# A change to a kernel

A Trainium2 kernel in raw Bass. Each change is traced through the code before it is run; then its result is given, and at the end why.

## The inputs

From the reference program:

~~~python
kernel_name = 'mk_flamingo_gated_d1_seqx_r2_8cf811'
~~~

The reference program's inputs, by name, type and shape:

~~~text
x: float32 [2, 2048, 512]
ctx_1024: float32 [2, 77, 512]
mask_BxS_ff1: float32 [2, 2048]
mask_BxS2_ik0: int32 [2, 77]
g_xattn: float32 [1]
g_ffn: float32 [1]
L0_xattn_Ws: float32 [512, 512]
L0_xattn_W: float32 [512, 512]
L0_xattn_w: float32 [512, 1]
L0_xattn_b: float32 [1, 512]
L0_xattn_Wcw: float32 [1, 512]
L0_xattn_bcw: float32 [1]
L0_xattn_Wcb: float32 [1, 512]
L0_xattn_bcb: float32 [1]
L0_ffn_clip_x: float32 [1]
L0_ffn_clip_down: float32 [1]
L0_ffn_w_gate: float32 [1408, 512]
L0_ffn_w_up: float32 [1408, 512]
L0_ffn_w_down: float32 [512, 1408]
~~~

## The kernel

This version passes the check below. Parts that the changes do not touch are left out, as marked.

~~~python
import concourse.bass as bass
from concourse import mybir
from contextlib import ExitStack
def flamingo_gated_block(nc, x, ctx_in, q_mask, g_xattn, g_ffn, Ws, W, w, b, Wcw, bcw, Wcb, bcb,
                         clip_x, clip_down, w_gate, w_up, w_down, out, h_spill):
    f32 = mybir.dt.float32
    bf16 = mybir.dt.bfloat16
    i32 = mybir.dt.int32
    i16 = mybir.dt.int16
    ALU = mybir.AluOpType
    ACT = mybir.ActivationFunctionType
    AX = mybir.AxisListType.X
    B, S, D = x.shape
    T = ctx_in.shape[1]
    I = w_gate.shape[0]
    P = 128
    TILES = B * S // P
    BT = S // P
    EC = D // P
# ... lines 20 to 24 left out
    NEG = -1e30
    PAD = -3e38
    EPS = 1e-5
    QMAX = 127.0
    MAGIC = 12582912.0
    XSLOT = 7
    STAGE = EC * T
    PIECES = 3 * STAGE
    PER_B, LAST = STAGE, 2 * STAGE
    WIDTH = (S, S - 512, 512)
    SLOT, NSLOT = 3 * S, 3
    UNITS = []
    for stage, sizes in enumerate(([3] * (STAGE // 3) + [STAGE % 3], [4] * (STAGE // 4), [12] * (STAGE // 12) + [4] * 2)):
        for n in sizes:
# ... lines 39 to 45 stand in the diff
    GB = -(-T // JT)
    assert S == Q4 * 512 and B == 2 and D == Q4 * P and T <= 32 * KG
    x_rows = x.rearrange("b s d -> (b s) d")
    out_rows = out.rearrange("b s d -> (b s) d")
    x_tiles = x_rows.rearrange("(t p) d -> p t d", p=P)
    stack = ExitStack()
    with stack:
        def sb(name, shape, dt=f32):
            return stack.enter_context(nc.sbuf_tensor(name, shape, dt))
        def sem(name):
            return stack.enter_context(nc.semaphore(name))
# ... lines 57 to 60 left out
        ring = big[:, 0:R0]
        F0 = R0 + EC * S
        xnT = big[:, R0:F0].rearrange("p (k c) -> p k c", k=EC)
        Z0 = F0 + 2 * S
        feat = big[:, F0:Z0].rearrange("p (s c) -> p s c", s=2)
# ... lines 66 to 68 left out
        ws_sb = big[:, Z0:Z0 + EC * D].rearrange("p (k e) -> p k e", k=EC)
# ... lines 70 to 77 left out
        def x_first(i):
            return early[:, i * D:(i + 1) * D] if i < FIT else late[:, (i - FIT) * D:(i - FIT + 1) * D]
        aux = sb("aux", [P, 7680])
        w_sb = aux[:, 0:2048].rearrange("p (k e) -> p k e", k=EC)
# ... lines 82 to 84 left out
        txtT = aux[:, 4096:4096 + EC * B * T].rearrange("p (k n) -> p k n", k=EC)
        wcb_bc = aux[:, 4736:4736 + 2 * EC * P].rearrange("p (c k m) -> p c k m", c=2, k=EC)
# ... lines 87 to 101 left out
        atxt = sb("atxt", [P, EC, B * T])
# ... lines 103 to 105 left out
        mask_last = sb("mask_last", [P, 1], i32)
        neg_last = sb("neg_last", [P, 1])
        rows16 = sb("rows16", [4 * EC, P])
        cols16 = sb("cols16", [P, 4, EC])
        wcol, bcol, cwcol = cols16[:, 0, :], cols16[:, 1, :], cols16[:, 2:4, :]
        scal = sb("scal", [P, 6])
        tg = sb("tg", [P, 2])
        sig = sb("sig", [P, 2])
        silu_warm = sb("silu_warm", [P, 2])
        maski = sb("maski", [P, KG, B], i32)
        negm = sb("negm", [P, KG, B])
        bn = sb("bn", [P, TILES, 6])
        mean = sb("mean", [P, TILES])
        var = sb("var", [P, TILES])
        rstd = sb("rstd", [P, TILES])
        ta = sb("ta", [P, TILES])
        tb = sb("tb", [P, TILES])
        mxn = sb("mxn", [P, TILES])
        mstd = sb("mstd", [P, TILES])
        smx = sb("smx", [P, Q4, Q4])
        block_sums = sb("block_sums", [P, 3, Q4])
        soft = sb("soft", [P, 3, TILES])
        num, den = soft[:, 0:2, :], soft[:, 2, :]
# ... lines 129 to 136 stand in the diff
        sgux = sb("sgux", [P, IC, 2])
        sd = sb("sd", [P, EC])
        hm = sb("hm", [P, RB * IC])
        ps = stack.enter_context(nc.psum_tensor("ps", [P, 8 * 512], f32))
        def bank(k):
            return ps[:, k * 512:(k + 1) * 512]
        def bankb(k):
            return bank(k).bitcast(bf16)
        LB = 7
        TB, FB, WB, AB, SOFTB = (3, 4), (5, 6), (7, 4), (2, 7, 7, 7), (3, 4, 3, 4)
        y_ready = sem("y_ready")
        out_stored = [sem(f"out_stored{k}") for k in range(3)]
        x_in = [sem(f"x_in{k}") for k in range(BT // 2)]
        xs_in = [sem(f"xs_in{k}") for k in range(4)]
        w_in = [sem(f"w_in{k}") for k in range(2)]
        ws_in = [sem(f"ws_in{k}") for k in range(2)]
        text_in = sem("text_in")
# ... lines 154 to 159 stand in the diff
        h_ready = sem("h_ready")
        h_stored = [sem(f"h_stored{k}") for k in range(SPILLED)]
        x1_ready = sem("x1_ready")
        scol_scaled = sem("scol_scaled")
        hq_ready = sem("hq_ready")
# ... lines 165 to 168 left out
        cols_ready = sem("cols_ready")
# ... lines 170 to 173 left out
        mask_in = sem("mask_in")
# ... lines 175 to 177 left out
        xn_transposed = sem("xn_transposed")
        projected = sem("projected")
        xnT_ready = sem("xnT_ready")
        feat_ready = sem("feat_ready")
        max_ready = sem("max_ready")
        sums_ready = sem("sums_ready")
        tanh_done = sem("tanh_done")
        shifted = sem("shifted")
        exp_done = sem("exp_done")
        soft_done = sem("soft_done")
# ... lines 188 to 200 left out
        wc_spread = sem("wc_spread")
        txt_transposed = sem("txt_transposed")
        txt_copied = sem("txt_copied")
        txt_projected = sem("txt_projected")
        atxt_ready = sem("atxt_ready")
# ... lines 206 to 210 left out
        soft_step = sem("soft_step")
# ... lines 212 to 214 left out
        mstd_step = sem("mstd_step")
# ... lines 216 to 228 left out
        def place(p):
            first, n, width = UNITS[UNIT_OF[p]]
            col = UNIT_OF[p] % NSLOT * SLOT + (p - first) * width
            return slice(col, col + width)
        def free_at(p):
            u = UNIT_OF[p]
            if u < NSLOT:
                return 0
            first, _, width = UNITS[u]
            before, n, old = UNITS[u - NSLOT]
            return before + min(n, -(-(p + 1 - first) * width // old))
# ... lines 240 to 248 stand in the diff
        FEATS, FEAT_AT = [], {}
        for ph in range(B * EC):
            turns = {3: (-17, -9, 2, 10), 5: (20, 30, 40, 50)}.get(ph, (10, 20, 30, 40))
            for part in range(Q4 if ph < EC + 2 else Q4 - 1):
                if ph:
                    for k in range(EC):
                        FEAT_AT[(ph - 1) * T + turns[part] + 2 * k] = len(FEATS), k
                FEATS.append((ph // EC, ph % EC, part, ph % 2, part * 512))
        for k in range(2):
            for i in range(EC):
                FEAT_AT[(B * EC - 1) * T + 10 + 12 * k + 2 * i] = len(FEATS), i
# ... lines 260 to 267 left out
        JOBS = [("gu", i) for i in range(IC)] + [("d", i) for i in range(EC)]
# ... lines 269 to 282 left out
        ROWQ = (Q4, Q4 - 1)
        MSTD_AT, SD_AT = 520, 530
        def store_out(sp, n):
            rb, j = order2[n // 4], n % 4
            sp.wait_ge(y_ready, n + 1)
            sp.dma_start(out_rows[(4 * rb + j) * P:(4 * rb + j + 1) * P, :], y[:, n % 3, :])\
              .then_inc(out_stored[n % 3], 16)
        @block.sync
        def _(sp):
# ... lines 292 to 298 stand in the diff
            def x_again(n):
                i = n % BT
                sp.dma_start(xs[:, i % 4, :], x_rows[(BT + i) * P:(BT + i + 1) * P, :]).then_inc(xs_in[i % 4], 16)
            def weight_in(job):
                kind, row = JOBS[job]
                if kind == "d":
                    sp.dma_start(wstage[:, :], w_down[row * P:(row + 1) * P, :]).then_inc(wt_in, 16)
                else:
                    sp.dma_start(wstage[:, 0:D], w_gate[row * P:(row + 1) * P, :]).then_inc(wt_in, 16)
                    sp.dma_start(wstage[:, D:2 * D], w_up[row * P:(row + 1) * P, :]).then_inc(wt_in, 16)
            for n in range(4):
                x_again(n)
            sp.wait_ge(crow_projected, 1)
            sp.wait_ge(txt_projected, EC)
            weight_in(0)
            for p in range(PIECES):
                if p in STATS_AT:
                    i = STATS_AT[p]
                    sp.wait_ge(stats_ready, BT + i + 1)
                    x_again(i + 4)
                if p in MAX1_AT and MAX1_AT[p] + 4 < BT:
                    i = MAX1_AT[p]
                    sp.wait_ge(max_ready, i + 1)
                    sp.wait_ge(xn_transposed, BT + i + 1)
                    x_again(i + 4)
                if p in QUANT_AT and QUANT_AT[p][1] == 3 and QUANT_AT[p][0] + 1 < NJOB:
                    sp.wait_ge(wq_ready, QUANT_AT[p][0] + 1)
                    weight_in(QUANT_AT[p][0] + 1)
            sp.wait_ge(max_ready, BT)
            sp.wait_ge(xn_transposed, TILES)
# ... lines 329 to 350 left out
            for n in range(TILES):
# ... lines 352 to 358 left out
                if q >= 1 and k < SPILLED and j % 2 == 0:
# ... lines 360 to 363 left out
                    sp.dma_start(h_slots[:, slot2[k], cut, :], h_spill[k][:, cut, :]).then_inc(h_loaded[k], 16)
            for n in range(TILES - 2, TILES):
                store_out(sp, n)
            for s in range(3):
                sp.wait_ge(out_stored[s], 16 * len(range(s, TILES, 3)))
        @block.gpsimd
        def _(pool):
# ... lines 371 to 378 left out
            pool.wait_ge(cols_ready, 1)
            nc.gpsimd.tensor_copy(wslide[:, :, 31:32], wcol.unsqueeze(2)).then_inc(wslide_ready, 1)
            for c, src in enumerate((g_xattn, g_ffn, clip_x, clip_down, bcw, bcb)):
                pool.dma_start(scal[:, c:c + 1], src.partition_broadcast(P)).then_inc(scal_in, 16)
            for part in range(Q4):
                for k in range(KG):
                    n = min(32, T - 32 * k)
                    pool.dma_start(maski[32 * part:32 * part + n, k, :], q_mask[:, 32 * k:32 * k + n].rearrange("b g -> g b"),
                                   allow_slow_non_contiguous=True).then_inc(mask_in, 16)
            for j in range(JT):
                n = len(range(j, T, JT))
                pool.dma_start(mask_last[32 * j:32 * j + n, :], q_mask[1:2, j::JT].rearrange("b g -> g b"),
                               allow_slow_non_contiguous=True).then_inc(mask_in, 16)
        @block.scalar
        def _(act):
            act.dma_start(rows16[0:EC, :], w.rearrange("(k p) o -> k (p o)", p=P)).then_inc(cols_in, 16)
# ... lines 395 to 403 stand in the diff
                                     ACT.Identity).then_inc(xnT_ready, 1)
            def copy_feat_first(part):
# ... lines 406 to 428 stand in the diff
            def exp_scores(bt, c):
                act.wait_ge(shifted, Q4 * bt + c + 1)
                es = e_sb[:, c, 0:ROWQ[bt] * KG * 32]
                nc.scalar.activation(es, es, ACT.Exp).then_inc(exp_done, 1)
            for u in range(UNIT_OF[EARLY], len(UNITS)):
                first, n, width = UNITS[u]
                at = u % NSLOT * SLOT
                unit = ring[:, at:at + n * width]
                act.wait_ge(sums_ready, first + n - EARLY)
                nc.scalar.activation(unit, unit, ACT.Tanh).then_inc(tanh_done, 1)
                if u in EXP_AFTER:
                    exp_scores(*EXP_AFTER[u])
            act.wait_ge(shifted, Q4 * B + 1)
            nc.scalar.activation(e_last, e_last, ACT.Exp).then_inc(exp_done, 1)
            act.wait_ge(soft_done, 1)
            for c in range(2):
                last = nc.scalar.activation(gate_ws[:, c, :], num[:, c, :], ACT.Tanh, bias=scal[:, 4 + c:5 + c])
            last.then_inc(ws_ready, 1)
            act.wait_ge(gates_ready, 1)
            nc.scalar.activation(silu_warm[:, :], tg[:, :], ACT.Silu)
            act.wait_ge(alpha_ready, 1)
            def scale_x(n):
# ... lines 451 to 453 left out
                nc.scalar.activation(xu[:, n % 2, :], xt[:, n % 3, :], ACT.Identity, bias=beta[:, n:n + 1],
                                     scale=alpha[:, n:n + 1]).then_inc(xu_ready, 1)
# ... lines 456 to 483 left out
            def scale_h(q, j):
                if q >= SLOTS and j == 0:
                    act.wait_ge(h_loaded[q - SLOTS], 16 * NC)
                part = h_slots[:, slot2[q], :, j * P:(j + 1) * P]
                nc.scalar.activation(h_int[:, slot2[q], :, j, 0:P], part, ACT.Copy, scale=gmax[:, 3:4]).then_inc(hu_ready, 1)
            def residual(n):
# ... lines 490 to 494 left out
                nc.scalar.activation(x1[:, n % 4, :], xres[n % XSLOT], ACT.Identity, bias=resB[:, g:g + 1],
                                     scale=resA[:, g:g + 1]).then_inc(x1_ready, 1)
# ... lines 497 to 504 left out
        def _(dve):
            steps = [0]
            def link(ins):
                steps[0] += 1
                ins.then_inc(dve_step, 1)
                dve.wait_ge(dve_step, steps[0])
            v = nc.vector
            def move(dst, src):
                return v.tensor_scalar(dst, src, 1.0, None, ALU.mult)
            def chained(lead, ops):
                for k, op in enumerate(ops):
                    if lead + k:
# ... lines 517 to 541 stand in the diff
                dve.wait_ge(stats_ready, first + n)
                chained(STAT * turn, mean_rstd_ops(slice(first, first + n)))
            def normalise(buf, i, turn):
                dve.wait_ge(dve_chain, STAT * (turn + 1))
                v.tensor_scalar(buf, buf, mean[:, i:i + 1], rstd[:, i:i + 1], ALU.subtract, ALU.mult)\
# ... lines 547 to 550 left out
            v.memset(negm[:, :, :], PAD)
            v.memset(neg_last[:, :], PAD)
            dve.wait_ge(cols_transposed, 1)
            v.tensor_copy(cols16[:, :, :], bank(7)[:, 0:4 * EC].rearrange("p (c k) -> p c k", c=4))\
             .then_inc(cols_ready, 1)
            def first_stats(g0, g1, turn):
                for g in range(g0, g1):
                    dve.wait_ge(x_in[g], 32)
                    for i in (2 * g, 2 * g + 1):
                        stats_of(x_first(i), i)
                block_stats(2 * g0, 2 * (g1 - g0), turn)
                for i in range(2 * g0, 2 * g1):
                    normalise(x_first(i), i, turn)
            def text_bias(e):
                dve.wait_ge(txt_projected, e + 1)
# ... lines 566 to 589 stand in the diff
                if p < PER_B:
                    src, bt = feat[:, e % 2, :], 0
                elif p < LAST:
                    src, bt = feat[:, e % 2, 0:S - 512], 1
                else:
                    home, col = LAST_FEAT[e]
                    src, bt = feat[:, home, col:col + 512], 1
                if free_at(p):
                    dve.wait_ge(scored, free_at(p))
                v.tensor_scalar(ring[:, place(p)], src, atxt[:, e, bt * T + t:bt * T + t + 1], None,
                                ALU.add).then_inc(sums_ready, 1)
            def copy_xnT(i):
                dve.wait_ge(xn_transposed, BT + i + 1)
                dve.wait_ge(projected, Q4 * EC)
                v.tensor_copy(xnT[:, :, i * P:(i + 1) * P], bank(TB[i % 2]).rearrange("p (k c) -> p k c", k=EC))\
                 .then_inc(xnT_ready, 1)
            def copy_feat(n):
                _, _, _, home, col = FEATS[n]
                dve.wait_ge(projected, n + 1)
                move(feat[:, home, col:col + 512], bank(FB[n % 2])).then_inc(feat_ready, 1)
            def soft_rho(bt):
                dve.wait_ge(scored, PER_B * (bt + 1))
                for k in range(KG):
                    v.tensor_scalar(rho_sb[:, k, :], bank(k), negm[:, k, bt:bt + 1], None, ALU.add).then_inc(rho_copied, 1)
# ... lines 614 to 658 left out
            def quantise_weights(job, step):
# ... lines 660 to 662 left out
                part = width // parts
# ... lines 664 to 668 left out
                elif step == 1:
                    dve.wait_ge(wt_step, lead + 1)
                    v.tensor_scalar(wsc[:, 0:parts], wsc[:, 0:parts], 1.0 / QMAX, None, ALU.mult).then_inc(wt_step, 1)
                    dve.wait_ge(wt_step, lead + 2)
                    v.reciprocal(wsc[:, 2:2 + parts], wsc[:, 0:parts]).then_inc(wt_step, 1)
                elif step == 2:
                    dve.wait_ge(wt_step, lead + 3)
                    for c in range(parts):
                        row_part = wstage[:, c * part:(c + 1) * part]
                        last = v.tensor_scalar(row_part, row_part, wsc[:, 2 + c:3 + c], MAGIC, ALU.mult, ALU.add)
                    last.then_inc(wt_step, 1)
                else:
# ... lines 681 to 683 left out
                    v.tensor_scalar(wq_sb[:, 0:width], whole, MAGIC, QMAX, ALU.subtract, ALU.min).then_inc(wq_ready, 1)
                    if kind == "d":
                        move(sd[:, row:row + 1], wsc[:, 0:1])
                    else:
                        move(sgu[:, row, :], wsc[:, 0:2])
            def copy_weights(job):
                kind, row = JOBS[job]
                cols = slice(row * P, (row + 1) * P)
                dve.wait_ge(wq_transposed, job + 1)
                if kind == "d":
                    move(wd[:, 0:8, cols], bankb(WB[0]).rearrange("p (j c) -> p j c", j=8))
                    move(wd[:, 8:IC, cols], bankb(WB[1])[:, 0:(IC - 8) * P]
                         .rearrange("p (j c) -> p j c", j=IC - 8)).then_inc(wq_copied, 1)
# ... lines 697 to 702 stand in the diff
                    dve.wait_ge(crow_projected, 1)
                    v.tensor_copy(crow[:, :, :, 0:T], bank(TB[0])[:, 0:2 * B * T].rearrange("p (c b t) -> p c b t", c=2, b=B))\
                     .then_inc(crow_ready, 1)
                if p == later(CROW_AT) + 1:
                    dve.wait_ge(crow_ready, 1)
                    v.tensor_copy(crow_last[:, :, :, :], crow[:, :, 1, 0:JT * GB].rearrange("p n (g j) -> p n j g", j=JT))
                if p in MAX0_AT:
                    i = MAX0_AT[p]
                    row_max(x_first(i), i)
                if p in STATS_AT:
                    i = STATS_AT[p]
                    dve.wait_ge(xs_in[i % 4], 16 * (i // 4 + 1))
                    stats_of(xs[:, i % 4, :], BT + i)
# ... lines 716 to 722 stand in the diff
                    i = NORM_AT[p]
                    dve.wait_ge(xs_in[i % 4], 16 * (BT // 4 + i // 4 + 1))
                    normalise(xs[:, i % 4, :], BT + i, 3)
                if p in MAX1_AT:
                    i = MAX1_AT[p]
                    row_max(xs[:, i % 4, :], BT + i).then_inc(max_ready, 1)
                if p in FEAT_COPY_AT:
                    if FEATS[FEAT_COPY_AT[p]][2] == 0 and p > T:
                        dve.wait_ge(sums_ready, T * (p // T) - EARLY)
# ... lines 732 to 735 left out
                    quantise_weights(*QUANT_AT[p])
                if p in RHO_AT:
                    soft_rho(RHO_AT[p])
                if p in SHIFT_AT:
                    soft_shift(*SHIFT_AT[p])
# ... lines 741 to 754 stand in the diff
                if p == later(SD_AT + 1):
                    dve.wait_ge(sd_transposed, 1)
                    v.tensor_copy(scol, bank(TB[0])).then_inc(scol_ready, 1)
                if p % T == 0:
                    dve.wait_ge(feat_ready, feats_before(p))
                    dve.wait_ge(atxt_ready, min(p // T, EC - 1) + 1)
                if p == EARLY:
# ... lines 762 to 785 stand in the diff
                scaled = v.reciprocal(gmax[:, 3:4], gmax[:, 2:3])
                if c:
                    scaled.then_inc(hscale_ready, 1)
# ... lines 789 to 796 stand in the diff
                if n >= 2:
                    dve.wait_ge(xq_transposed, n - 1)
                v.tensor_scalar(xq[:, n % 2, :], xu[:, n % 2, :], -QMAX - 1.0, QMAX, ALU.max, ALU.min)\
# ... lines 800 to 808 stand in the diff
                    if rb + 1 < RB and i in (1, 3, 5, 7):
                        quantise_x(4 * (rb + 1) + i // 2)
                    dve.wait_ge(silu_done, m + 1)
                    dve.wait_ge(up_done, m + 1)
# ... lines 813 to 816 left out
                    v.scalar_tensor_tensor(h_slots[:, rb % SLOTS, i, :], bank(3 + m % 3), sgux[:, i, 1:2],
                                           sg[:, m % 2, :], ALU.mult, ALU.mult).then_inc(h_ready, 1)
# ... lines 819 to 824 left out
            v.tensor_scalar(scol, scol, gmax[:, 2:3], tg[:, 1:2], ALU.mult, ALU.mult).then_inc(scol_scaled, 1)
            def clip_h(q, j):
                rows = slice(j * P, (j + 1) * P)
# ... lines 828 to 835 left out
            for q in range(RB):
                for j in range(4):
# ... lines 838 to 846 left out
                    v.tensor_tensor(y[:, n % 3, :], y[:, n % 3, :], x1[:, n % 4, :], ALU.add).then_inc(y_ready, 1)
        @block.tensor
        def _(pe):
            mm = nc.tensor.matmul
            def transpose_rows(buf, i):
                pe.wait_ge(xn_ready, i + 1)
                if i >= 2:
                    pe.wait_ge(xnT_ready, i - 1)
                for k in range(EC):
                    last = nc.tensor.transpose(bank(TB[i % 2])[:, k * P:(k + 1) * P], buf[:, k * P:(k + 1) * P], ident[:, :])
                last.then_inc(xn_transposed, 1)
            def project(n, steps=range(EC)):
                bt, e, part, _, _ = FEATS[n]
                if 0 in steps:
                    pe.wait_ge(xnT_ready, BT * bt + 4 * (part + 1))
                    if n >= 2:
                        pe.wait_ge(feat_ready, n - 1)
                for k in steps:
                    last = mm(bank(FB[n % 2]), w_sb[:, k, e * P:(e + 1) * P], xnT[:, k, part * 512:(part + 1) * 512],
                              start=(k == 0), stop=(k == EC - 1), skip_group_check=True)
                if EC - 1 in steps:
                    last.then_inc(projected, 1)
            def project_text(e):
                for k in range(EC):
                    last = mm(bank(AB[e])[:, 0:B * T], ws_sb[:, k, e * P:(e + 1) * P],
                              txtT[:, k, :], start=(k == 0), stop=(k == EC - 1))
                last.then_inc(txt_projected, 1)
            def keep_warm(n):
                for _ in range(n):
                    mm(bank(WB[0])[:, 0:P], identb[:, :], identb[:, :], start=True, stop=True)
            pe.wait_ge(consts_ready, 1)
# ... lines 878 to 883 stand in the diff
                    col = (k % 2) * B * T + bt * T
# ... lines 885 to 906 stand in the diff
                e, t = p // T % EC, p % T
                unit = ring[:, place(p)]
                if p == UNITS[UNIT_OF[p]][0]:
                    pe.wait_ge(tanh_done, UNIT_OF[p] + 1)
                if p < LAST:
                    k, g = t // 32, t % 32
                    for part in range(Q4 if p < PER_B else Q4 - 1):
                        last = mm(bank(k)[32 * part:32 * part + 32, :], wslide[:, e, 31 - g:63 - g],
                                  unit[:, part * 512:(part + 1) * 512], start=(e == 0 and g == 0), stop=True,
                                  skip_group_check=True)
                else:
                    j, g = t % JT, t // JT
                    last = mm(bank(LB)[32 * j:32 * j + 32, :], wslide[:, e, 31 - g:63 - g], unit,
                              start=(e == 0 and g == 0), stop=True, skip_group_check=True)
                last.then_inc(scored, 1)
            def transpose_last():
                pe.wait_ge(rho_copied, 2 * KG + 1)
                for c in range(Q4):
                    last = nc.tensor.transpose(bank(SOFTB[0])[:, c * P:(c + 1) * P], rho_sb[:, 0, c * P:(c + 1) * P],
                                               ident[:, :])
                last.then_inc(rho_transposed, 1)
            def transpose_scores(bt, c):
                if c >= 2:
                    pe.wait_ge(shifted, Q4 * bt + c - 1)
                for k in range(KG):
                    last = nc.tensor.transpose(bank(SOFTB[c])[:, k * P:(k + 1) * P], rho_sb[:, k, c * P:(c + 1) * P],
                                               ident[:, :])
                last.then_inc(rho_transposed, 1)
            def transpose_weights(job, half):
                kind, _ = JOBS[job]
                if half == 0:
# ... lines 938 to 940 left out
                    else:
                        pe.wait_ge(atxt_ready, EC)
# ... lines 943 to 946 left out
                for bk, col, src in chunks[4:] if half else chunks[:4]:
                    last = nc.tensor.transpose(bankb(WB[bk])[:, col:col + P], wq_sb[:, src:src + P], identb[:, :])
                if half:
                    last.then_inc(wq_transposed, 1)
            for p in range(PIECES):
                if p in TEXT_AT:
                    pe.wait_ge(ws_in[1], 16)
                    pe.wait_ge(atxt_ready, TEXT_AT[p])
                    project_text(TEXT_AT[p])
                if p == CROW_AT:
                    pe.wait_ge(wc_spread, 1)
                    pe.wait_ge(w_in[1], 16)
                    pe.wait_ge(xnT_ready, BT)
                    for c in range(2):
                        for k in range(EC):
                            last = mm(bank(TB[0])[:, c * B * T:(c + 1) * B * T], wcb_bc[:, c, k, :], txtT[:, k, :],
                                      start=(k == 0), stop=(k == EC - 1))
                    last.then_inc(crow_projected, 1)
                if p in NORM_AT:
                    if NORM_AT[p] == 0:
                        pe.wait_ge(crow_ready, 1)
                    transpose_rows(xs[:, NORM_AT[p] % 4, :], BT + NORM_AT[p])
                if p in FEAT_AT:
                    n, k = FEAT_AT[p]
                    project(n, (k,))
                if p in WT_AT:
                    transpose_weights(*WT_AT[p])
                if p == SD_AT + 1:
                    pe.wait_ge(sd_spread, 1)
                    for j in range(EC):
                        last = nc.tensor.transpose(bank(TB[0])[:, j * P:(j + 1) * P], sd_bc[:, j, :], ident[:, :])
                    last.then_inc(sd_transposed, 1)
                if p == PER_B:
                    pe.wait_ge(rho_copied, KG)
# ... lines 981 to 983 left out
                if p in TSCORE_AT:
                    bt, c = TSCORE_AT[p]
                    if c == 0:
                        pe.wait_ge(rho_copied, KG * (bt + 1))
                        pe.wait_ge(feat_ready, feats_before(p))
                    transpose_scores(bt, c)
                score(p)
            pe.wait_ge(shifted, Q4 * B)
            transpose_last()
# ... lines 993 to 999 stand in the diff
                if n >= 2:
                    pe.wait_ge(xqT_ready, n - 1)
                for k in range(EC):
                    last = nc.tensor.transpose(bankb(6 + n % 2)[:, k * P:(k + 1) * P],
                                               xq[:, n % 2, k * P:(k + 1) * P], identb[:, :])
                last.then_inc(xq_transposed, 1)
            pe.wait_ge(alpha_ready, 1)
            pe.wait_ge(wq_copied, IC + EC)
            def first_rows(t):
                pe.wait_ge(xqT_ready, t + 1)
                cols = slice(t * P, (t + 1) * P)
                for i in range(FIRST_STEPS):
                    for g in range(2):
                        for k in range(EC):
                            last = mm(bank(3 * g + i)[:, cols], wgu8[:, 2 * k + g, i * P:(i + 1) * P],
                                      xqT[:, 0, k, cols], start=(k == 0), stop=(k == EC - 1))
                        if t == BTL - 1:
                            last.then_inc(up_done if g else gate_done, 1)
# ... lines 1018 to 1023 left out
            for rb in range(RB):
                pe.wait_ge(xqT_ready, 4 * (rb + 1))
                for i in range(FIRST_STEPS if rb == 0 else 0, IC):
                    m = rb * IC + i
                    for g in range(2):
                        if m >= 3:
                            pe.wait_ge(silu_done if g == 0 else h_ready, m - 2)
                        for k in range(EC):
                            last = mm(bank(3 * g + m % 3), wgu8[:, 2 * k + g, i * P:(i + 1) * P],
# ... lines 1033 to 1042 left out
            for q in range(RB):
                for j in range(4):
# ... lines 1045 to 1048 left out
                    for i in range(IC):
                        last = mm(bank(n % 6), hq[:, q % 2, i, j * P:(j + 1) * P], wd[:, i, :],
# ... lines 1051 to 1073 left out
~~~

## The check

Each version is built for the chip and then run in the instruction-level simulator with its race detector on. The run must end, and the outputs must be finite and agree with the reference within bounds. A version can fail by a data race, a semaphore race, a deadlock, NaN or inf, wrong values, a read of memory that it has not written, or a refusal by the build. The simulator fills memory that was never written with NaN and refuses most reads of bytes that still belong to an earlier tile.

## Change 1, to the kernel above

~~~diff
--- before.py
+++ after.py
@@ -39,7 +39,7 @@
             UNITS.append((sum(u[1] for u in UNITS), n, WIDTH[stage]))
     assert sum(u[1] for u in UNITS) == PIECES
     UNIT_OF = [u for u, (_, n, _) in enumerate(UNITS) for _ in range(n)]
-    EARLY = 6
+    EARLY = 9
     KG = -(-T // 32)
     Q4 = 4
     JT = 4
@@ -129,8 +129,9 @@
         gate_ws = sb("gate_ws", [P, 2, TILES])
         resA = sb("resA", [P, TILES])
         resB = sb("resB", [P, TILES])
-        alpha = sb("alpha", [P, TILES])
-        beta = sb("beta", [P, TILES])
+        ab = sb("ab", [P, 2, TILES])
+        alpha, beta = ab[:, 0, :], ab[:, 1, :]
+        tgr = sb("tgr", [P, TILES])
         gmax = sb("gmax", [P, 4])
         wsc = sb("wsc", [P, 4])
         sgu = sb("sgu", [P, IC, 2])
@@ -154,6 +155,7 @@
         wq_ready = sem("wq_ready")
         wt_in = sem("wt_in")
         alpha_ready = sem("alpha_ready")
+        late_sums = sem("late_sums")
         sgux_ready = sem("sgux_ready")
         xu_ready = sem("xu_ready")
         xt_in = [sem(f"xt_in{k}") for k in range(3)]
@@ -240,9 +242,9 @@
         MAX0_AT = {12 + 4 * i: i for i in range(BT)}
         TEXT_AT = {2 + 12 * (e - 1): e for e in range(1, EC)}
         BIAS_AT = {later(at): e for at, e in TEXT_AT.items()}
-        CROW_AT = 8
+        SPREAD_AT, CROW_AT, MASK_AT = 18, 30, 82
         STATS_AT = {84 + 4 * i: i for i in range(BT)}
-        CHAIN_AT = {148 + 2 * k: k for k in range(3)}
+        CHAIN_AT = {148 + 2 * k: k for k in range(2)}
         NORM_AT = {164 + 6 * i: i for i in range(BT)}
         MAX1_AT = {at + 2: i for at, i in NORM_AT.items()}
         COPY_AT = {later(at): i for at, i in NORM_AT.items()}
@@ -292,7 +294,11 @@
             def x_pair(g):
                 for i in (2 * g, 2 * g + 1):
                     sp.dma_start(x_first(i), x_rows[i * P:(i + 1) * P, :]).then_inc(x_in[g], 16)
-            for g in range(BT // 2):
+            x_pair(0)
+            x_pair(1)
+            sp.dma_start(w_sb[:, :, 0:P], W.rearrange("(k p) e -> p k e", p=P)[:, :, 0:P]).then_inc(w_in[0], 16)
+            sp.dma_start(ws_sb[:, :, 0:P], Ws.rearrange("(k p) e -> p k e", p=P)[:, :, 0:P]).then_inc(ws_in[0], 16)
+            for g in range(2, BT // 2):
                 x_pair(g)
             sp.dma_start(ws_sb[:, :, P:D], Ws.rearrange("(k p) e -> p k e", p=P)[:, :, P:D]).then_inc(ws_in[1], 16)
             sp.dma_start(w_sb[:, :, P:D], W.rearrange("(k p) e -> p k e", p=P)[:, :, P:D]).then_inc(w_in[1], 16)
@@ -395,9 +401,8 @@
             for c, src in enumerate((b, Wcw, Wcb)):
                 act.dma_start(rows16[EC * (c + 1):EC * (c + 2), :], src.rearrange("o (k p) -> (o k) p", p=P))\
                    .then_inc(cols_in, 16)
+            act.wait_ge(x_in[0], 32)
             act.dma_start(txt, ctx_in.rearrange("b t d -> t b d")).then_inc(text_in, 16)
-            act.dma_start(w_sb[:, :, 0:P], W.rearrange("(k p) e -> p k e", p=P)[:, :, 0:P]).then_inc(w_in[0], 16)
-            act.dma_start(ws_sb[:, :, 0:P], Ws.rearrange("(k p) e -> p k e", p=P)[:, :, 0:P]).then_inc(ws_in[0], 16)
             def copy_first(i):
                 act.wait_ge(xn_transposed, i + 1)
                 nc.scalar.activation(xnT[:, :, i * P:(i + 1) * P], bank(TB[i % 2]).rearrange("p (k c) -> p k c", k=EC),
@@ -406,23 +411,39 @@
                 act.wait_ge(projected, part + 1)
                 nc.scalar.activation(feat[:, 0, part * 512:(part + 1) * 512], bank(FB[part % 2]), ACT.Identity)\
                   .then_inc(feat_ready, 1)
-            def early_tanh(part):
+            def early_tanh(part, t0, t1):
                 act.wait_ge(feat_ready, part + 1)
                 act.wait_ge(atxt_ready, 1)
                 cols = slice(part * 512, (part + 1) * 512)
-                for t in range(EARLY):
+                for t in range(t0, t1):
                     last = nc.scalar.activation(ring[:, t * S + part * 512:t * S + part * 512 + 512], feat[:, 0, cols], ACT.Tanh, bias=atxt[:, 0, t:t + 1])
                     if part == Q4 - 1 and t % 3 == 2:
                         last.then_inc(tanh_done, 1)
             for i in range(4):
                 copy_first(i)
+            act.wait_ge(txt_transposed, 1)
+            for h in range(2):
+                last = nc.scalar.activation(txtT[:, 2 * h:2 * h + 2, :],
+                                            bank(h)[:, 0:2 * B * T].rearrange("p (k n) -> p k n", k=2), ACT.Identity)
+            last.then_inc(txt_copied, 1)
             copy_feat_first(0)
-            for part in range(1, Q4):
-                for i in range(4 * part, 4 * part + 4):
-                    copy_first(i)
-                early_tanh(part - 1)
-                copy_feat_first(part)
-            early_tanh(Q4 - 1)
+            act.wait_ge(txt_projected, 1)
+            nc.scalar.activation(atxt[:, 0, :], bank(AB[0])[:, 0:B * T], ACT.Identity, bias=bcol[:, 0:1])\
+              .then_inc(atxt_ready, 1)
+            for i in range(4, 8):
+                copy_first(i)
+            early_tanh(0, 0, 6)
+            copy_feat_first(1)
+            early_tanh(1, 0, 6)
+            for i in range(8, 12):
+                copy_first(i)
+            early_tanh(0, 6, EARLY)
+            early_tanh(1, 6, EARLY)
+            early_tanh(2, 0, 6)
+            early_tanh(3, 0, 6)
+            act.wait_ge(late_sums, 3)
+            rest = ring[:, 6 * S:9 * S].rearrange("p (t r) -> p t r", t=3)[:, :, 1024:S]
+            nc.scalar.activation(rest, rest, ACT.Tanh).then_inc(tanh_done, 1)
             act.wait_ge(scal_in, 96)
             nc.scalar.activation(tg[:, :], scal[:, 0:2], ACT.Tanh)
             nc.scalar.activation(sig[:, :], scal[:, 2:4], ACT.Exp, scale=-1.0).then_inc(gates_ready, 1)
@@ -517,25 +538,26 @@
                         dve.wait_ge(dve_chain, lead + k)
                     ins = op()
                     ins.then_inc(dve_chain, 1)
-            def rsqrt_ops(o, a, tmp):
-                ops = [lambda: v.tensor_scalar(tmp.bitcast(i32), a.bitcast(i32), 1, None, ALU.logical_shift_right),
-                       lambda: v.tensor_scalar(o.bitcast(i32), tmp.bitcast(i32), -1.0, float(0x5f3759df),
-                                               ALU.mult, ALU.add)]
-                for _ in range(3):
-                    ops += [lambda: v.tensor_tensor(tmp, o, o, ALU.mult),
-                            lambda: v.scalar_tensor_tensor(tmp, tmp, -0.5, a, ALU.mult, ALU.mult),
-                            lambda: v.scalar_tensor_tensor(o, tmp, 1.5, o, ALU.add, ALU.mult)]
-                return ops
+            def rsqrt_ops(o, a, t, q):
+                return [lambda: v.tensor_scalar(o.bitcast(i32), a.bitcast(i32), -0.5, float(0x5f3759df),
+                                                ALU.mult, ALU.add),
+                        lambda: v.tensor_tensor(t, o, o, ALU.mult),
+                        lambda: v.tensor_tensor(t, t, a, ALU.mult),
+                        lambda: v.scalar_tensor_tensor(q, t, -10.0 / 3.0, t, ALU.add, ALU.mult),
+                        lambda: v.scalar_tensor_tensor(o, q, 5.0, o, ALU.add, ALU.mult),
+                        lambda: v.tensor_tensor(t, o, o, ALU.mult),
+                        lambda: v.scalar_tensor_tensor(t, t, -0.5 * 0.375 ** 3, a, ALU.mult, ALU.mult),
+                        lambda: v.scalar_tensor_tensor(o, t, 1.5 * 0.375, o, ALU.add, ALU.mult)]
             def mean_rstd_ops(s):
-                st, mn, vr, rs, a, c = bn[:, s, :], mean[:, s], var[:, s], rstd[:, s], ta[:, s], tb[:, s]
+                st, mn, rs = bn[:, s, :], mean[:, s], rstd[:, s]
+                a, c, q = ta[:, s], tb[:, s], var[:, s]
                 return [lambda: v.tensor_tensor(mn, st[:, :, 1], st[:, :, 4], ALU.add),
                         lambda: v.tensor_scalar(mn, mn, 0.5, None, ALU.mult),
                         lambda: v.tensor_tensor(a, st[:, :, 1], st[:, :, 4], ALU.subtract),
                         lambda: v.scalar_tensor_tensor(a, a, 0.25, a, ALU.mult, ALU.mult),
-                        lambda: v.tensor_tensor(c, st[:, :, 2], st[:, :, 5], ALU.add),
-                        lambda: v.scalar_tensor_tensor(vr, c, 1.0 / D, a, ALU.mult, ALU.add),
-                        lambda: v.tensor_scalar(c, vr, EPS, None, ALU.add)] + rsqrt_ops(rs, c, a)
-            STAT = 7 + 2 + 3 * 3
+                        lambda: v.scalar_tensor_tensor(c, st[:, :, 2], D * EPS, st[:, :, 5], ALU.add, ALU.add),
+                        lambda: v.scalar_tensor_tensor(c, c, 1.0 / D, a, ALU.mult, ALU.add)] + rsqrt_ops(rs, c, a, q)
+            STAT = 6 + 8
             def stats_of(src, i):
                 v.bn_stats(bn[:, i, :], src).then_inc(stats_ready, 1)
             def block_stats(first, n, turn):
@@ -566,24 +588,32 @@
                 v.tensor_scalar(atxt[:, e, :], bank(AB[e])[:, 0:B * T],
                                 bcol[:, e:e + 1], None, ALU.add).then_inc(atxt_ready, 1)
             first_stats(0, 2, 0)
-            dve.wait_ge(txt_transposed, 1)
-            v.tensor_copy(txtT[:, 0:2, :], bank(0)[:, 0:2 * B * T].rearrange("p (k n) -> p k n", k=2))
-            v.tensor_copy(txtT[:, 2:4, :], bank(1)[:, 0:2 * B * T].rearrange("p (k n) -> p k n", k=2))\
-             .then_inc(txt_copied, 1)
             first_stats(2, 4, 1)
-            text_bias(0)
             first_stats(4, BT // 2, 2)
-            dve.wait_ge(cols_ready, 1)
-            v.tensor_copy(wcb_bc, cwcol.unsqueeze(3).to_broadcast([P, 2, EC, P])).then_inc(wc_spread, 1)
-            dve.wait_ge(mask_in, 16 * (Q4 * KG + JT))
-            full = T // 32
-            v.tensor_scalar(negm[:, 0:full, :], maski[:, 0:full, :], -NEG, NEG, ALU.mult, ALU.add)
-            for part in range(Q4):
-                rows = slice(32 * part, 32 * part + T - 32 * full)
-                v.tensor_scalar(negm[rows, full:KG, :], maski[rows, full:KG, :], -NEG, NEG, ALU.mult, ALU.add)
-            for j in range(JT):
-                rows = slice(32 * j, 32 * j + len(range(j, T, JT)))
-                v.tensor_scalar(neg_last[rows, :], mask_last[rows, :], -NEG, NEG, ALU.mult, ALU.add)
+            for i in range(12, BT):
+                dve.wait_ge(xnT_ready, i)
+                dve.wait_ge(xn_transposed, i + 1)
+                v.tensor_copy(xnT[:, :, i * P:(i + 1) * P], bank(TB[i % 2]).rearrange("p (k c) -> p k c", k=EC))\
+                 .then_inc(xnT_ready, 1)
+            for part in (2, 3):
+                dve.wait_ge(feat_ready, part)
+                dve.wait_ge(projected, part + 1)
+                move(feat[:, 0, part * 512:(part + 1) * 512], bank(FB[part % 2])).then_inc(feat_ready, 1)
+            dve.wait_ge(feat_ready, Q4)
+            dve.wait_ge(atxt_ready, 1)
+            for t in range(6, EARLY):
+                v.tensor_scalar(ring[:, t * S + 1024:(t + 1) * S], feat[:, 0, 1024:S], atxt[:, 0, t:t + 1], None,
+                                ALU.add).then_inc(late_sums, 1)
+            def masks():
+                dve.wait_ge(mask_in, 16 * (Q4 * KG + JT))
+                full = T // 32
+                v.tensor_scalar(negm[:, 0:full, :], maski[:, 0:full, :], -NEG, NEG, ALU.mult, ALU.add)
+                for part in range(Q4):
+                    rows = slice(32 * part, 32 * part + T - 32 * full)
+                    v.tensor_scalar(negm[rows, full:KG, :], maski[rows, full:KG, :], -NEG, NEG, ALU.mult, ALU.add)
+                for j in range(JT):
+                    rows = slice(32 * j, 32 * j + len(range(j, T, JT)))
+                    v.tensor_scalar(neg_last[rows, :], mask_last[rows, :], -NEG, NEG, ALU.mult, ALU.add)
             dve.wait_ge(consts_ready, 2)
             def add_text(p):
                 e, t = p // T % EC, p % T
@@ -697,6 +727,11 @@
                 else:
                     move(wgu8[:, :, cols], bankb(WB[0]).rearrange("p (j c) -> p j c", j=2 * EC)).then_inc(wq_copied, 1)
             for p in range(EARLY, PIECES):
+                if p == SPREAD_AT:
+                    dve.wait_ge(cols_ready, 1)
+                    v.tensor_copy(wcb_bc, cwcol.unsqueeze(3).to_broadcast([P, 2, EC, P])).then_inc(wc_spread, 1)
+                if p == MASK_AT:
+                    masks()
                 if p in BIAS_AT:
                     text_bias(BIAS_AT[p])
                 if p == later(CROW_AT):
@@ -716,7 +751,7 @@
                 if p in CHAIN_AT:
                     k = CHAIN_AT[p]
                     dve.wait_ge(stats_ready, TILES)
-                    chained(STAT * 3 + 6 * k, mean_rstd_ops(slice(BT, TILES))[6 * k:6 * k + 6])
+                    chained(STAT * 3 + 7 * k, mean_rstd_ops(slice(BT, TILES))[7 * k:7 * k + 7])
                 if p in COPY_AT:
                     copy_xnT(COPY_AT[p])
                 if p in NORM_AT:
@@ -741,14 +776,22 @@
                 if p in SUMS_AT:
                     soft_sums(*SUMS_AT[p])
                 if p == MSTD_AT:
-                    v.tensor_scalar(mstd[:, :], var[:, :], EPS, None, ALU.add).then_inc(mstd_step, 1)
+                    v.tensor_tensor(ta[:, :], bn[:, :, 1], bn[:, :, 4], ALU.subtract)
+                    v.tensor_tensor(tb[:, :], bn[:, :, 2], bn[:, :, 5], ALU.add).then_inc(mstd_step, 1)
                     dve.wait_ge(mstd_step, 1)
-                    v.tensor_tensor(mstd[:, :], mstd[:, :], rstd[:, :], ALU.mult).then_inc(mstd_step, 1)
+                    v.scalar_tensor_tensor(ta[:, :], ta[:, :], 0.25, ta[:, :], ALU.mult, ALU.mult).then_inc(mstd_step, 1)
                     dve.wait_ge(mstd_step, 2)
+                    v.scalar_tensor_tensor(var[:, :], tb[:, :], 1.0 / D, ta[:, :], ALU.mult, ALU.add)\
+                     .then_inc(mstd_step, 1)
+                    dve.wait_ge(mstd_step, 3)
+                    v.scalar_tensor_tensor(mstd[:, :], var[:, :], EPS, rstd[:, :], ALU.add, ALU.mult)\
+                     .then_inc(mstd_step, 1)
+                    dve.wait_ge(mstd_step, 4)
                     v.tensor_tensor(mstd[:, :], mstd[:, :], mxn[:, :], ALU.mult)
                     dve.wait_ge(gates_ready, 1)
+                    v.tensor_scalar(tgr[:, :], rstd[:, :], tg[:, 0:1], None, ALU.mult)
                     v.tensor_scalar(sig[:, :], sig[:, :], 1.0, None, ALU.add).then_inc(mstd_step, 1)
-                    dve.wait_ge(mstd_step, 3)
+                    dve.wait_ge(mstd_step, 5)
                     v.reciprocal(sig[:, :], sig[:, :])
                 if p == SD_AT:
                     v.tensor_copy(sd_bc, sd[:, :].unsqueeze(2).to_broadcast([P, EC, P])).then_inc(sd_spread, 1)
@@ -762,24 +805,29 @@
                     dve.wait_ge(feat_ready, Q4)
                     dve.wait_ge(atxt_ready, 1)
                 add_text(p)
+            def weighted_mean(first, last):
+                link(v.reciprocal(den[:, first:last], den[:, first:last]))
+                return v.tensor_tensor(num[:, :, first:last], num[:, :, first:last],
+                                       den[:, first:last].unsqueeze(1).to_broadcast([P, 2, last - first]), ALU.mult)
+            dve.wait_ge(soft_step, 3 * Q4 * B)
+            link(weighted_mean(0, TILES - Q4))
             soft_last()
             dve.wait_ge(soft_step, 3 * Q4 * B + 3)
-            link(v.reciprocal(den[:, :], den[:, :]))
-            v.tensor_tensor(num[:, :, :], num[:, :, :], den[:, :].unsqueeze(1).to_broadcast([P, 2, TILES]), ALU.mult)\
-             .then_inc(soft_done, 1)
+            weighted_mean(TILES - Q4, TILES).then_inc(soft_done, 1)
             dve.wait_ge(ws_ready, 1)
-            link(v.tensor_tensor(ta[:, :], gate_ws[:, 0, :], rstd[:, :], ALU.mult))
-            link(v.tensor_scalar(resA[:, :], ta[:, :], tg[:, 0:1], 1.0, ALU.mult, ALU.add))
-            link(v.tensor_tensor(resB[:, :], resA[:, :], resA[:, :], ALU.mult))
-            link(v.tensor_tensor(resB[:, :], resB[:, :], var[:, :], ALU.mult))
+            link(v.tensor_tensor(ta[:, :], gate_ws[:, 0, :], tgr[:, :], ALU.mult))
+            link(v.scalar_tensor_tensor(resB[:, :], ta[:, :], 1.0, var[:, :], ALU.add, ALU.mult))
+            link(v.scalar_tensor_tensor(resB[:, :], ta[:, :], 1.0, resB[:, :], ALU.add, ALU.mult))
             link(v.tensor_scalar(resB[:, :], resB[:, :], EPS, None, ALU.add))
-            for op in rsqrt_ops(alpha[:, :], resB[:, :], tb[:, :]):
+            for op in rsqrt_ops(alpha, resB[:, :], tb[:, :], resA[:, :]):
                 link(op())
-            link(v.tensor_tensor(alpha[:, :], alpha[:, :], resA[:, :], ALU.mult))
-            link(v.tensor_tensor(tb[:, :], mstd[:, :], alpha[:, :], ALU.mult))
+            link(v.scalar_tensor_tensor(alpha, ta[:, :], 1.0, alpha, ALU.add, ALU.mult))
+            link(v.tensor_tensor(tb[:, :], mstd[:, :], alpha, ALU.mult))
             def scale_of(src, c, turn):
                 link(v.tensor_reduce(gmax[:, 0:1], src, AX, ALU.max, apply_absolute_value=True))
                 v.tensor_copy(bcast[:, :], gmax[:, 0:1].to_broadcast([P, P])).then_inc(max_spread, 1)
+                if turn == 1:
+                    link(v.scalar_tensor_tensor(beta, mean[:, :], -1.0, alpha, ALU.mult, ALU.mult))
                 dve.wait_ge(max_transposed, turn)
                 link(v.tensor_reduce(gmax[:, 1:2], bank(6)[:, 0:P], AX, ALU.max))
                 link(v.tensor_scalar(gmax[:, 2:3], gmax[:, 1:2], sig[:, c:c + 1], 1.0 / QMAX, ALU.mult, ALU.mult))
@@ -789,8 +837,7 @@
                 else:
                     link(scaled)
             scale_of(tb[:, :], 0, 1)
-            link(v.tensor_scalar(alpha[:, :], alpha[:, :], gmax[:, 3:4], None, ALU.mult))
-            v.scalar_tensor_tensor(beta[:, :], mean[:, :], -1.0, alpha[:, :], ALU.mult, ALU.mult).then_inc(alpha_ready, 1)
+            v.tensor_scalar(ab[:, :, :], ab[:, :, :], gmax[:, 3:4], None, ALU.mult).then_inc(alpha_ready, 1)
             v.tensor_scalar(sgux[:, :, :], sgu[:, :, :], gmax[:, 2:3], None, ALU.mult).then_inc(sgux_ready, 1)
             def quantise_x(n):
                 dve.wait_ge(xu_ready, n + 1)
@@ -800,9 +847,9 @@
                  .then_inc(xq_ready, 1)
             for n in range(4):
                 quantise_x(n)
+            v.tensor_scalar(resA[:, :], ta[:, :], 1.0, None, ALU.add)
             link(v.tensor_tensor(tb[:, :], ta[:, :], mean[:, :], ALU.mult))
-            link(v.tensor_tensor(tb[:, :], gate_ws[:, 1, :], tb[:, :], ALU.subtract))
-            link(v.tensor_scalar(resB[:, :], tb[:, :], tg[:, 0:1], None, ALU.mult))
+            link(v.scalar_tensor_tensor(resB[:, :], gate_ws[:, 1, :], tg[:, 0:1], tb[:, :], ALU.mult, ALU.subtract))
             for rb in range(RB):
                 for i in range(IC):
                     m = rb * IC + i
@@ -878,6 +925,10 @@
             pe.wait_ge(cols_in, 64)
             nc.tensor.transpose(bank(7)[:, 0:4 * EC], rows16[:, :], ident[0:4 * EC, 0:4 * EC])\
               .then_inc(cols_transposed, 1)
+            pe.wait_ge(cols_ready, 1)
+            keep_warm(60)
+            for i in range(4):
+                transpose_rows(x_first(i), i)
             pe.wait_ge(text_in, 16)
             for k in range(EC):
                 for bt in range(B):
@@ -885,22 +936,21 @@
                     last = nc.tensor.transpose(bank(k // 2)[:, col:col + T], txt[:, bt, k * P:(k + 1) * P],
                                                ident[0:T, 0:T])
             last.then_inc(txt_transposed, 1)
-            pe.wait_ge(cols_ready, 1)
-            keep_warm(60)
-            for i in range(4):
-                transpose_rows(x_first(i), i)
+            pe.wait_ge(w_in[0], 16)
+            project(0)
             pe.wait_ge(txt_copied, 1)
             pe.wait_ge(ws_in[0], 16)
             project_text(0)
-            pe.wait_ge(w_in[0], 16)
-            project(0)
+            for i in range(4, 8):
+                transpose_rows(x_first(i), i)
+            project(1)
             keep_warm(24)
-            for part in range(1, Q4):
-                for i in range(4 * part, 4 * part + 4):
-                    transpose_rows(x_first(i), i)
-                project(part)
-                if part == 1:
-                    keep_warm(16)
+            for i in range(8, 12):
+                transpose_rows(x_first(i), i)
+            for k in range(EC):
+                project(2, (k,))
+                transpose_rows(x_first(12 + k), 12 + k)
+            project(3)
             pe.wait_ge(wslide_ready, 1)
             pe.wait_ge(atxt_ready, 1)
             def score(p):
@@ -993,7 +1043,7 @@
             keep_warm(100)
             pe.wait_ge(max_spread, 1)
             nc.tensor.transpose(bank(6)[:, 0:P], bcast[:, :], ident[:, :]).then_inc(max_transposed, 1)
-            keep_warm(40)
+            keep_warm(28)
             FIRST_STEPS = 3
             def transpose_xq(n):
                 pe.wait_ge(xq_ready, n + 1)
~~~

### Trace

1. Hunks in order.
- `EARLY` 6 to 9.
- `alpha`, `beta` become views of `ab`; `tgr` and semaphore `late_sums` are new.
- `CROW_AT` 8 to 30, `SPREAD_AT`=18, `MASK_AT`=82, `CHAIN_AT` in two parts.
- SP takes the first `w_sb`/`ws_sb` loads. ACT waits on `x_in[0]` before loading `txt`.
- ACT takes the `txtT` copies (banks 0, 1), `atxt[:,0,:]` (bank 2), xnT tiles 0..11, feat parts 0, 1, the early tanh and `rest`.
- DVE: new `rsqrt_ops`, `STAT`=14, xnT tiles 12..15, feat parts 2, 3, late sums in the ring; `masks()` and `wcb_bc` move into the loop; `var`/`mstd` are recomputed at 520; the tail algebra changes and the weighted mean is split.
- PE: start order changes; `project(2)` interleaves with transposes 12..15; `keep_warm(28)`.

2. Constants. `txtT` spans 4096 to 4712, since EC*B*T = 616 with T = 77, EC = 4, B = 2. S = 2048, D = 512, BT = 16, TILES = 32, KG = 3. Units 0, 1, 2 hold pieces 0..8, in three slots of 3*S columns. `UNIT_OF[9]` is 3, so ACT's main loop starts at unit 3 and its first wait is `first + n - EARLY` = 9+3-9 = 3, matching `sums_ready` counted from piece 9.

3. Does `tanh_done` reach 3 at the right moments? `early_tanh(3, 0, 6)` increments at t=2 and t=5. `early_tanh(0, 6, EARLY)` and part 1 increment nothing. `rest` gives the third. ACT is strict FIFO by the Trainium skill, and parts 0..2 of units 0 and 1 precede part 3, while parts 0 and 1 precede `rest` for unit 2. Columns 0..1023 of pieces 6..8 come from ACT and 1024..2047 from DVE, which `act.wait_ge(late_sums, 3)` covers. The view [P,3,1024] starts at 6*S + 1024 and ends at 9*S: inside slot 2. PE waits for 3 before piece 6. Closed.

4. Could ring slot 2 still hold x tiles when ACT writes it? The lines placing `early` and `late` are omitted. However `row_max(x_first(i), i)` runs at p = 12..72, and before the change DVE had already written slot 2 at p = 6..8 and slot 0 at p = 9..11. The x tiles therefore cannot lie in those slots. Closed.

5. `xnT_ready` now has two incrementers. ACT brings it to 12. DVE at i=12 waits for 12 and `xn_transposed` 13, then gives 13 to 16. No wait can be met by either side out of turn. PE at tile 14 waits `i - 1` = 13, so bank 3's tile 12 has been read; tile 15 waits 14 for bank 4. `project(3)` waits 16.

6. `feat_ready` likewise: ACT 1 and 2; DVE waits 2 and `projected` 3 before part 2, then 3 and `projected` 4. `project(2)` writes bank 5 after `feat_ready` 1, and `project(3)` writes bank 6 after 2. During `project(2, (k,))` the transposes write banks 3 and 4, so another bank's accumulation is not disturbed. Closed.

7. Startup cycle? DVE runs all three `first_stats` with no wait on PE. PE transposes tiles 0..3 while ACT copies them; PE then transposes text into banks 0, 1; ACT waits `txt_transposed` and copies. PE does `project(0)` and waits `txt_copied`; ACT provides that before its wait on `projected` 1. PE does `project_text(0)`; ACT waits `txt_projected` 1. Tiles 4..7 and `project(1)` follow, then ACT's `copy_feat_first(1)` and tiles 8..11. PE's `project(2)` needs 12, which ACT gives. ACT's `early_tanh(2, ...)` needs DVE part 2, which needs `projected` 3. No circle.

8. Is `bcol` written before ACT reads it as bias? DVE increments `cols_ready` with the `cols16` copy; PE waits on it before keep_warm, and its later matmul increments `txt_projected`, which ACT awaits. Ordered by chain. The bias write of `atxt[:,0,:]` increments `atxt_ready`, and `early_tanh` waits for it. Bank 2 is not reused until PE has waited `atxt_ready` 1; banks 0 and 1 are protected by `txt_copied`. DVE's later increments of `atxt_ready` follow `project_text(1)`, which waits for 1. Closed.

9. Moved loads: `w_in[0]` and `ws_in[0]` each still receive one 16, now from SP; PE waits 16. ACT's wait `x_in[0]` 32 is met by both DMAs of pair 0, issued without conditions.

10. `SPREAD_AT`, `CROW_AT`, `BIAS_AT`: DVE spreads at 18, PE consumes at 30 after `wc_spread`. SP holds weight staging behind `crow_projected`, so staging starts later, not earlier. Two gaps: `later` is not printed, and `BIAS_AT` needs `later(2)` at least 9 because DVE now starts at 9; `QUANT_AT` is not printed, and its first entry must not stop DVE before piece 29 is summed. Neither printed line shows a failure. `masks()` at 82 precedes any `soft_rho`, the first of which waits for scored 308.

11. Rsqrt arithmetic: seed `-0.5*int + magic`; t = a*o²; q = t² - 10t/3; o = (q+5)*o is 8/3 of o(15/8 - 10t/8 + 3t²/8). The last two operations use 0.375 and 0.375³, a Newton step on 0.375*o. A 3.4% seed leaves about 1e-4, then about 1.5e-8. `c` already contains EPS through D*EPS/D. The list holds 6+8 = 14 = `STAT`; late chain pieces of 7 and 7 end at 56 = STAT*4, which `normalise` turn 3 awaits.

12. `var` is now scratch in the chain. Is it restored? At 520 it becomes tb/D + 0.25*diff², with `mstd_step` 1..5 separating each dependent pair. `tgr` reads `tg` after `gates_ready`, whose increment follows the Tanh on ACT. After that block `var` is next read in the tail. Closed.

13. Tail. 3*Q4*B = 24 steps precede `soft_last`, consistent with the old total of +3. Tiles 0..27 are normalised first; batch 1 has three parts in the main stage (tiles 16..27), and `soft_last` owns 28..31. The second call gives `soft_done`. `ta` carries tanh, so (ta+1)²var+EPS matches the old resB. `beta` = -mean*alpha before scaling, and `ab` then scales both by `gmax[:, 3:4]`. The new resB, ws1*tg - ta*mean, equals the old form.

14. `resA` is now final only after `quantise_x`. Could `residual` read it early? It reads `resB` in the same instruction, and `resB` is also finished there, two linked operations after `resA`. The wait itself is omitted, but any wait that covers resB covers resA.

15. Each new operand is SBUF or a single PSUM input on ACT or DVE. Growth is 128 bytes per partition. No fault is found. The riskiest new access is ACT's `rest` over DVE-written sums, closed by `late_sums` 3. The remaining doubt is the unseen `later` and `QUANT_AT`, which could only produce a hang. The forecast is a pass.

Verdict before the run: it passes the check (chance of passing: 80 in 100).

### Result

The version failed with a data race.

~~~text
RaceCondition: Single-core race (core 0)
READ(aux) without proper synchronization with prior op WRITE(aux) that updates w_in1 to 16, but this READ only waited on w_in1 >= 0. The prior op is SDMA packets on HWDGE queue of SP (qSPDynamicHW) engines 0,1,2,3,4,5,6,7,8,9,10,11,12,13,14,15 (#19 on engine 0).
Prior Instruction I-71 :  SP DMACopy out=[dt.float32@aux_set+128:[[7680, 128], [512, 4], [1, 384]]] in=[dt.float32@in_L0_xattn_W_dram_set+128:[[512, 128], [65536, 4], [1, 384]]] queue=qSPDynamicHW mode=Copy oob_is_err=True cce_op=AluOpType.bypass single_packet=False ant_dge_precooked=True  update:S[w_in1]+=16
Current Instruction I-5370 :  PE Matmult wait:S[feat_ready]>=3 out=[dt.float32@ps_set+2560:[[4096, 128], [1, 512]]] in=[dt.float32@big_set+18432:[[33792, 128], [1, 512]], dt.float32@aux_set+128:[[7680, 128], [1, 128]]] start_tensor_calc=True stop_tensor_calc=False tile_size=(128, 128) tile_position=(0, 0) 
~~~

## Trying a fix

The message names a PE matmul that reads `aux` from column 128 and waited on `w_in1 >= 0`, while SP's load of `w_sb[:, :, P:D]` raises `w_in1` to 16. Columns 128 to 255 of `w_sb[:, 0, :]` are the block e = 1; output offset 2560 is bank 5, and the wait `feat_ready >= 3` is n - 1 for n = 4. So this is `project(4, (0,))`, which `FEAT_AT` puts at piece 0*T + 10 = 10. The only printed PE wait on `w_in[1]` stands in the `CROW_AT` branch. At `CROW_AT` 8 it preceded piece 10; the change to 30 put it twenty pieces after. A repair can wait for 16 before the first projection with e above 0. Placing it there frees it from the crow's position. `ws_in[1]` is still awaited inside every `TEXT_AT` branch, and `project` has its own `xnT_ready` wait, so neither has the same slip.

~~~diff
--- before.py
+++ after.py
@@ -1006,5 +1006,4 @@
                 if p == CROW_AT:
                     pe.wait_ge(wc_spread, 1)
-                    pe.wait_ge(w_in[1], 16)
                     pe.wait_ge(xnT_ready, BT)
                     for c in range(2):
@@ -1019,4 +1018,6 @@
                 if p in FEAT_AT:
                     n, k = FEAT_AT[p]
+                    if n == Q4 and k == 0:
+                        pe.wait_ge(w_in[1], 16)
                     project(n, (k,))
                 if p in WT_AT:
~~~

PE now waits for the whole second load of `w_sb` at piece 10, before its first read of columns 128 and up; every later projection follows in PE order. The load is issued by SP at its start without a wait on a later PE step in the printed lines, so no circle is added. The crow matmuls read `wcb_bc` and `txtT`, not `w_sb`. What remains is a fault hidden behind this one: `later(2)` below 9 or an early `QUANT_AT` entry would hang. Chance of passing: 79 in 100.

The patched version passed the check.

The run confirms the race is gone and that neither `later` nor `QUANT_AT` hung it; the patched version was not run on a chip. Moving the wait cures the fault: PE's queue puts it before every later projection, and the crow matmuls read only `wcb_bc` and `txtT`. It gives up only PE's freedom to pass piece 10 before the load lands. The rest of the change was not tested hunk by hunk.

## Why change 1 failed

The rule that decides is that a read must be ordered after its load has landed, here by a wait for the full count of the load's semaphore; the Trainium skill's DMA page makes the full completion count the evidence of landed data. Before the change, the wait in the `CROW_AT` branch at piece 8 stood first on PE, so it covered the projections from piece 10 on. A chip has no such order either, so unlanded weights could be read there (not run).

The trace in hindsight. Step 10 went wrong. It listed `SPREAD_AT`, `CROW_AT`, `BIAS_AT` and checked the spread and the weight staging, but did not ask which PE reads relied on the waits inside the `CROW_AT` block. Setting the old 8 and the new 30 beside the first projection in `FEAT_AT` would have shown the race.

Of the `w_sb` and `ws_sb` loads, step 9 followed only `w_in[0]` and `ws_in[0]`, so the second load was never paired with its readers. Step 15's "No fault is found" is false as well, and its remaining doubt, confined to the unseen `later` and `QUANT_AT`, left out `w_in[1]`; the race came from neither, and the patched version ran to its end with both unchanged. The arithmetic recounted in steps 5, 11 and 13 holds.

To carry over. When a block that holds a semaphore wait moves later in an engine's loop, list every access between the old and new positions that needed that wait, on that engine or on another engine ordered behind it, such as `project(4)` at 10 between `CROW_AT` 8 and 30.
